# A change to a kernel

A Trainium2 kernel in raw Bass. Each change is traced through the code before it is run; then its result is given, and at the end why.

## The inputs

The reference program's inputs, by name, type and shape:

~~~text
L0_attn_x: float32 [8, 512, 128]
L0_attn_Wq: float32 [128, 128]
L0_attn_bq: float32 [128]
L0_attn_Wk: float32 [128, 128]
L0_attn_bk: float32 [128]
L0_attn_Wv: float32 [128, 128]
L0_attn_bv: float32 [128]
L0_attn_Wo: float32 [128, 128]
L0_attn_bo: float32 [128]
L0_ffn_g1: float32 [128]
L0_ffn_be1: float32 [128]
L0_ffn_mix_w: float32 [128, 128]
L0_ffn_mix_b: float32 [128]
L0_ffn_g2: float32 [128]
L0_ffn_be2: float32 [128]
L0_ffn_router_w: float32 [128, 8]
L0_ffn_w1: float32 [8, 128, 512]
L0_ffn_b1: float32 [8, 512]
L0_ffn_w2: float32 [8, 512, 128]
L0_ffn_b2: float32 [8, 128]
L0_c: float32 [8, 128]
L0_wmod: float32 [128, 768]
L1_attn_phase: float32 [4, 128]
L1_attn_Wq: float32 [128, 512]
L1_attn_bq: float32 [512]
L1_attn_Wk: float32 [128, 512]
L1_attn_bk: float32 [512]
L1_attn_Wv: float32 [128, 512]
L1_attn_bv: float32 [512]
L1_attn_Wo: float32 [512, 128]
L1_attn_bo: float32 [128]
L1_ffn_Wqkv: float32 [6, 128, 3072]
L1_ffn_q_scale: float32 [6, 64]
L1_ffn_k_scale: float32 [6, 64]
L1_ffn_Wo: float32 [6, 1024, 128]
L1_ffn_ln_g: float32 [6, 128]
L1_ffn_ln_b: float32 [6, 128]
L1_ffn_W1: float32 [6, 128, 682]
L1_ffn_b1: float32 [6, 682]
L1_ffn_W2: float32 [6, 341, 128]
L1_ffn_b2: float32 [6, 128]
L1_c: float32 [8, 128]
L1_wmod: float32 [128, 768]
~~~

## The kernel

This version passes the check below. Parts that the changes do not touch are left out, as marked.

~~~python
from contextlib import ExitStack
import numpy as np
import concourse.bass as bass
from concourse import mybir
F32 = mybir.dt.float32
BF16 = mybir.dt.bfloat16
ACT = mybir.ActivationFunctionType
ALU = mybir.AluOpType
AX_X = mybir.AxisListType.X
B, T, D = 8, 512, 128
P = 128
TT = T // P
EPS = 1e-5
BANK = 512
# ... lines 15 to 18 left out
DEPTH, H2, HD2, WIN = 6, 16, 64, 32
INNER = H2 * HD2
QK_SCALE = 8.0
DI = 341
PADW = WIN + 1
XW = PADW + T
LN_RANGE = 2.0 ** 20
def constants():
# ... lines 27 to 31 left out
    half = HD0 // 2
# ... lines 33 to 46 left out
    c["lower"] = np.broadcast_to(np.tril(np.ones((E0, E0), f), -1).reshape(1, -1), (P, E0 * E0)).copy()
    t = np.arange(P) % TB
    c["mask1"] = np.where(t[:, None] == t[None, :], 0, NEG).astype(f)
    q = (np.arange(P) % WIN)[:, None]
    k = np.arange(2 * WIN)[None, :]
    ok = (q <= k) & (q >= k - WIN)
    first = ok & ((np.arange(P)[:, None] >= 64) | (k >= WIN))
# ... lines 54 to 60 left out
    power = ((tok - T // 2) / f(WIN // 2)).astype(f)
# ... lines 62 to 77 left out
    def sb(self, ctx, name, shape, dt=F32):
        return ctx.enter_context(self.nc.sbuf_tensor(name, shape, dt))
# ... lines 80 to 83 left out
def prelude(core, A, C):
# ... lines 85 to 92 left out
    with ExitStack() as ctx:
# ... lines 94 to 102 left out
        px = core.ps(ctx, "px", [P, 4, BANK])
        pm = core.ps(ctx, "pm", [P, 2, BANK])
        pw = core.ps(ctx, "pw", [P, 2, BANK])
        names = ["L0_attn_Wq", "L0_attn_Wk", "L0_attn_Wv", "L0_attn_Wo"]
        NSMALL = 6 + 2 + 2 + 4 + 4
        with nc.Block() as block:
# ... lines 109 to 127 left out
            def _(pe):
# ... lines 129 to 141 left out
                for l in range(2):
                    for j in range(6):
                        at = (l * 6 + j) * B
                        mm = pe.matmul(pm[:, 1, at:at + B], wmod[:, l, P * j:P * j + P], sct[:, l, :],
                                       start=True, stop=True)
                mm.then_inc(mod_done, 1)
# ... lines 148 to 155 left out
            def _(act):
# ... lines 157 to 166 left out
                for n in range(B * TT // 4):
                    act.wait_ge(turned, n + 1)
                    act.activation(S.xr[:, n, :], px[:, n % 4, :], ACT.Identity).then_inc(taken, 1)
# ... lines 170 to 197 left out
def norm_stage(core, source, target, scale, shift, batches=B, shifted_from=None):
# ... lines 199 to 203 left out
    def stage(before):
        with ExitStack() as ctx:
            pc = core.ps(ctx, tag + "_pc", [P, U, BANK])
            pv = core.ps(ctx, tag + "_pv", [P, U, BANK])
# ... lines 208 to 254 left out
def attention0(core):
    nc, S = core.nc, core
    names = ("proj_done rope_step q_ready parts_step v_done v_ready rep_done rep_taken score_done max_ready maxt_done "
             "part_step rows_ready gated st_done exp_done pv_done o_ready ot_done onorm_step of_done of_ready y_done "
             "x_ready hs_ready zeroed sel_ready").split()
    sm = {n: core.sem("a0_" + n) for n in names}
# ... lines 261 to 264 left out
    KR = NP * NP * HD0
# ... lines 266 to 269 left out
    with ExitStack() as ctx:
# ... lines 271 to 288 left out
        ring = core.ps(ctx, "a0_ring", [P, 4, BANK])
        og = core.ps(ctx, "a0_og", [P, 2, BANK])
        t1 = core.ps(ctx, "a0_t1", [P, BANK])
        t2 = core.ps(ctx, "a0_t2", [P, BANK])
        with nc.Block() as block:
# ... lines 294 to 300 left out
            def _(pool):
# ... lines 302 to 306 left out
                with pool.Fori(0, B - 1) as b:
                    pool.wait_ge(sm["v_done"], b + 1)
# ... lines 309 to 321 left out
            def _(pe):
# ... lines 323 to 328 left out
                def one(b, last):
                    pe.wait_ge(sm["onorm_step"], b * 8 + 1)
                    for c in range(TT):
                        mm = pe.matmul(t1[:, P * c:P * c + P], hs[:, P * c:P * c + P], S.w0[:, 2, :], start=True, stop=True)
                    mm.then_inc(sm["v_done"], 1)
                    def stack(h):
# ... lines 335 to 339 left out
                        for x in range(2):
                            if h and x:
                                pe.wait_ge(sm["rep_taken"], (b * H0 + h) * 2)
                            for i in range(NP):
                                mm = pe.matmul(og[0:KR, x, :], sel[:, x, i, h, :], parts[:, i, x, :], start=(i == 0),
                                               stop=(i == NP - 1))
                            mm.then_inc(sm["rep_done"], 1)
                    def largest(h):
                        pe.wait_ge(sm["rep_taken"], (b * H0 + h) * 2 + 2)
                        for c in range(TT):
# ... lines 350 to 352 left out
                            pe.matmul(ring[:, n % 4, :], qs[0:KR, 0, h, P * c:P * c + P], qs[0:KR, 1, h, :], start=True,
                                      stop=True).then_inc(sm["score_done"], 1)
                    pe.wait_ge(sm["exp_done"], b * NE + 1)
                    def turn_maxima(half):
                        pe.wait_ge(sm["max_ready"], b * NE + NE // 2 * (half + 1))
                        if half == 0:
                            pe.wait_ge(sm["x_ready"], b + 1)
# ... lines 360 to 372 left out
                    def scores(n):
# ... lines 374 to 378 left out
                        pe.matmul(ring[:, n % 4, :], qs[0:KM, 1, GH * g + j, P * c:P * c + P], qs[0:KM, 0, GH * g + j, :],
# ... lines 380 to 418 left out
                    pe.matmul(t2[:, :], S.w0[:, 3, :], of[:, :], start=True, stop=True).then_inc(sm["y_done"], 1)
# ... lines 420 to 424 left out
            def _(act):
                def one(b, last):
                    def copy_out(g):
# ... lines 428 to 430 left out
                        act.activation(os_[:, g % 2, :], og[:, g % 2, :], ACT.Identity).then_inc(sm["o_ready"], 1)
                    for h in range(H0):
                        for x in range(2):
                            act.wait_ge(sm["rep_done"], (b * H0 + h) * 2 + x + 1)
                            act.activation(qs[0:KR, x, h, :], og[0:KR, x, :], ACT.Identity).then_inc(sm["rep_taken"], 1)
                    for m in range(NE):
# ... lines 437 to 440 left out
                        act.activation(pt[:, to:to + 2, :], ring[:, s:s + 2, :], ACT.Exp,
# ... lines 442 to 446 left out
                    act.activation(of[:, :], t2[:, :], ACT.Identity).then_inc(sm["of_ready"], 1)
# ... lines 448 to 453 left out
            def _(dve):
                def prepare(b):
                    for i in range(2):
                        for half, (table, out) in enumerate(((S.cos0, ta), (S.sin0, tb))):
                            dve.wait_ge(sm["proj_done"], b * 4 + 2 * i + half + 1)
                            at = 2 * half + i
                            dve.scalar_tensor_tensor(out=out[:, i, :], in0=t2[:, :], scalar=S.bq[:, at:at + 1], in1=table[:, :],
# ... lines 461 to 471 left out
                def one(b, last):
                    dve.wait_ge(sm["v_done"], b + 1)
                    dve.tensor_tensor(vv[:, :, :, 0:HD0], t1[:, :].rearrange("p (c h d) -> p c h d", c=TT, h=H0),
                                      S.bv0[:, :].rearrange("p (h d) -> p h d", h=H0).unsqueeze(1).broadcast_to([P, TT, H0, HD0]),
                                      ALU.add).then_inc(sm["v_ready"], 1)
                    def maxima(h):
                        for c in (0, 2):
                            m = h * TT + c
                            dve.wait_ge(sm["score_done"], b * NS + m + 2)
                            dve.tensor_reduce(mx[:, h // HH, c:c + 2, h % HH], ring[:, m % 4:m % 4 + 2, :], AX_X, ALU.max,
# ... lines 482 to 504 left out
                    for g in range(4):
# ... lines 506 to 510 left out
                        dve.tensor_tensor(o, t[:, :, :, 0:HD0], rc[:, :, :].unsqueeze(3).broadcast_to([P, TT, GH, HD0]),
                                          ALU.mult).then_inc(sm["onorm_step"], 1)
                    dve.wait_ge(sm["y_done"], b + 1)
# ... lines 514 to 516 left out
                    dve.tensor_tensor(S.xr[:, b, :], S.xr[:, b, :], tx[:, :], ALU.add).then_inc(sm["x_ready"], 1)
                dve.sem_inc(sm["onorm_step"], 1)
                dve.sem_inc(sm["x_ready"], 1)
                dve.memset(sel[:, :, :, :, :].rearrange("p x i h m -> p (x i h m)"), 0.0).then_inc(sm["sel_ready"], 1)
                dve.wait_ge(sm["sel_ready"], 1)
                heads = S.identb[:, :].rearrange("p (h d) -> p h d", h=H0).unsqueeze(2).broadcast_to([P, H0, NP, HD0])
# ... lines 523 to 533 left out
def mix_stage(core, A):
    nc, S = core.nc, core
    loaded, mixed, step, done = core.sem("mix_loaded"), core.sem("mix_done"), core.sem("mix_step"), core.sem("mix_added")
    with ExitStack() as ctx:
# ... lines 538 to 540 left out
        pm = core.ps(ctx, "mix_ps", [P, 4, BANK])
# ... lines 542 to 562 left out
def router_stage(core, A, comb, b1t, b2t):
# ... lines 564 to 569 left out
    with ExitStack() as ctx:
# ... lines 571 to 575 left out
        mx, sm = core.sb(ctx, "rt_max", [P, N]), core.sb(ctx, "rt_sum", [P, N])
# ... lines 577 to 580 left out
        pl = core.ps(ctx, "rt_pl", [P, BANK])
        pb = core.ps(ctx, "rt_pb", [P, BANK])
        pt = core.ps(ctx, "rt_pt", [P, 4, BANK])
        with nc.Block() as block:
# ... lines 585 to 591 left out
            def _(pe):
                pe.wait_ge(loaded, 64)
                for n in range(N):
                    b, c = n // TT, n % TT
                    mm = pe.matmul(pl[:, E0 * n:E0 * n + E0], S.xa[:, b, PADW + P * c:PADW + P * c + P], w[:, :],
                                   start=True, stop=True)
                mm.then_inc(logits, 1)
                pe.transpose(pb[:, 0:32], b1[:, :], S.ident[0:32, 0:32])
                pe.transpose(pb[:, 32:40], b2[:, :], S.ident[0:8, 0:8]).then_inc(biases, 1)
# ... lines 601 to 608 left out
            def _(act):
# ... lines 610 to 612 left out
                for b in range(B):
                    act.wait_ge(turned, b + 1)
                    act.activation(comb[:, b, :], pt[0:96, b % 4, :], ACT.Identity).then_inc(taken, 1)
# ... lines 616 to 619 left out
            def _(dve):
# ... lines 621 to 627 left out
                def wide(ap):
                    return ap[:, :].unsqueeze(2).broadcast_to([P, N, E0])
                def pairs(ap):
                    return ap[:, :, :].rearrange("p n (e o) -> p n e o", e=E0)
                def by_expert():
                    return pr[:, :, :].unsqueeze(3).broadcast_to([P, N, E0, E0])
                def by_other():
                    return pr[:, :, :].unsqueeze(2).broadcast_to([P, N, E0, E0])
# ... lines 636 to 645 left out
                ordered(dve.tensor_tensor(eq[:, :, :], eq[:, :, :], low[:, :].unsqueeze(1).broadcast_to([P, N, E0 * E0]),
# ... lines 647 to 660 left out
                dve.tensor_copy(b1t[:, :], pb[:, 0:32])
                dve.tensor_copy(b2t[:, :], pb[:, 32:40])
def experts_stage(core, comb, w1, w2, b1t, b2t):
    nc, S = core.nc, core
    FC = F0 // P
    NH = E0 * FC
    sm = {n: core.sem("ex_" + n) for n in "h_done h_ready y_done c_done c_ready y_ready acc_ready x_ready".split()}
    with ExitStack() as ctx:
# ... lines 669 to 672 left out
        ph = core.ps(ctx, "ex_ph", [P, 4, BANK])
        py = core.ps(ctx, "ex_py", [P, 2, BANK])
        pc = core.ps(ctx, "ex_pc", [P, 2, BANK])
        with nc.Block() as block:
            @block.tensor
            def _(pe):
                pe.wait_ge(S.experts_loaded, 32)
                with pe.Fori(0, B) as b:
# ... lines 681 to 689 left out
                    def down(e):
                        pe.wait_ge(sm["y_ready"], b * E0 + e + 1)
                        for f in range(FC):
                            n = e * FC + f
                            pe.wait_ge(sm["h_ready"], b * NH + n + 5)
                            mm = pe.matmul(py[:, e % 2, :], w2[:, e, f, :], hs[:, n % (2 * FC), :], start=(f == 0),
                                           stop=(f == FC - 1))
                        mm.then_inc(sm["y_done"], 1)
# ... lines 698 to 703 left out
            def _(act):
# ... lines 705 to 707 left out
                with act.Fori(0, B) as b:
                    for e in range(E0):
                        act.wait_ge(sm["y_done"], b * E0 + e + 1)
# ... lines 711 to 717 left out
                        act.activation(cs[:, e % 2, :], pc[:, e % 2, :], ACT.Identity).then_inc(sm["c_ready"], 1)
            @block.vector
            def _(dve):
                dve.sem_inc(sm["y_ready"], 2)
                dve.sem_inc(sm["y_done"], 2)
                dve.sem_inc(sm["x_ready"], 1)
                with dve.Fori(0, B) as b:
                    for e in range(E0):
                        dve.wait_ge(sm["y_done"], b * E0 + e + 3)
# ... lines 727 to 731 left out
                    dve.scalar_tensor_tensor(out=S.xr[:, b, :], in0=acc[:, :], scalar=S.mod[:, 0, 5, bass.ds(b, 1)],
                                             in1=S.xr[:, b, :], op0=ALU.mult, op1=ALU.add).then_inc(sm["x_ready"], 1)
            @block.gpsimd
            def _(pool):
                pool.sem_inc(sm["acc_ready"], 2)
                with pool.Fori(0, B) as b:
                    pool.wait_ge(sm["x_ready"], b + 1)
# ... lines 739 to 770 left out
def attention1(core, A, C):
    nc, S = core.nc, core
    sm = {n: core.sem("a1_" + n) for n in ("loaded loaded_cast trig_step trig_ready sin_done hs_ready proj_done act_ready dve_ready s_done v_done "
                                           "max_ready sub_ready exp_done sum_ready rsum_ready norm_ready t_done t_ready "
                                           "v_ready o_done o_ready y_done gated x_ready start setup").split()}
# ... lines 776 to 782 left out
    with ExitStack() as ctx:
# ... lines 784 to 788 left out
        mask = core.sb(ctx, "a1_mask", [P, P], BF16)
# ... lines 790 to 798 left out
        vs = core.sb(ctx, "a1_v", [P, 2, 4, HD1])
        pr = core.sb(ctx, "a1_p", [P, 2, 4, P])
        pn = core.sb(ctx, "a1_pn", [P, 2, 4, P])
        at = core.sb(ctx, "a1_pt", [P, 2, 4, P])
# ... lines 803 to 805 left out
        ring = core.ps(ctx, "a1_ring", [P, 4, BANK])
        ps = core.ps(ctx, "a1_s", [P, 2, BANK])
        po = core.ps(ctx, "a1_po", [P, BANK])
        py = core.ps(ctx, "a1_py", [P, BANK])
        with nc.Block() as block:
# ... lines 811 to 825 left out
            def _(pool):
                pool.dma_start(mask[:, :], C["mask1"]).then_inc(sm["loaded_cast"], 16)
                pool.wait_ge(sm["loaded_cast"], 16)
                with pool.Fori(0, B) as b:
                    pool.wait_ge(sm["v_done"], b * NG + 1)
                    pool.tensor_copy(hs[:, :], S.h[:, b, :]).then_inc(sm["hs_ready"], 1)
                    for g in range(NG):
                        pool.wait_ge(sm["rsum_ready"], b * NG + g + 1)
                        pool.wait_ge(sm["t_done"], b * NG + g + 1)
                        pool.tensor_tensor(pn[:, g % 2, :, :], pr[:, g % 2, :, :],
                                           rs[:, g % 2, :].unsqueeze(2).broadcast_to([P, 4, P]),
                                           ALU.mult).then_inc(sm["norm_ready"], 1)
            @block.tensor
            def _(pe):
                pe.wait_ge(sm["loaded"], NLOAD)
                pe.wait_ge(sm["setup"], 1)
                pe.sem_inc(sm["v_done"], 1)
                pe.sem_inc(sm["t_done"], 2)
                with pe.Fori(0, B) as b:
                    pe.wait_ge(sm["hs_ready"], b + 1)
                    for n in range(2 * H1):
# ... lines 847 to 854 left out
                        pe.matmul(ring[:, 2 * k + h % 2, :], w[:, HD1 * h:HD1 * h + HD1], hs[:, :], start=True,
                                  stop=True).then_inc(sm["proj_done"], 1)
                    def scores(g):
# ... lines 858 to 861 left out
                        pe.matmul(ps[:, g % 2, :], S.identb[:, :], mask4[:, :, :].rearrange("p n m -> p (n m)"), start=True,
                                  stop=False, skip_group_check=True)
                        for i in range(4):
                            for part in range(2):
                                mm = pe.matmul(ps[:, g % 2, P * i:P * i + P],
                                               qp[:, part, 4 * g + i, :, :].rearrange("p h t -> p (h t)"),
                                               kp[:, part, 4 * g + i, :, :].rearrange("p h t -> p (h t)"),
                                               start=False, stop=(part == 1), skip_group_check=True)
                        mm.then_inc(sm["s_done"], 1)
                        if g >= 2:
                            pe.wait_ge(sm["v_ready"], b * NG + g)
                        for h in range(H1):
                            for i in range(4):
                                at_ = TB * (4 * g + i)
                                mm = pe.matmul(ring[TB * h:TB * h + TB, g % 2, P * i:P * i + P], hs[:, at_:at_ + TB],
                                               wv[:, HD1 * h:HD1 * h + HD1], start=True, stop=True)
                        mm.then_inc(sm["v_done"], 1)
                    def turn(g):
# ... lines 880 to 882 left out
                        for i in range(4):
                            tr = pe.transpose(ring[:, 2 + g % 2, P * i:P * i + P], pn[:, g % 2, i, :], S.ident[:, :])
                        tr.then_inc(sm["t_done"], 1)
                    def weighted(g):
# ... lines 887 to 889 left out
                        for i in range(4):
                            mm = pe.matmul(po[:, P * i:P * i + P], vs[:, g % 2, i, :], at[:, g % 2, i, :], start=True, stop=True)
                        mm.then_inc(sm["o_done"], 1)
# ... lines 893 to 900 left out
                    pe.wait_ge(sm["x_ready"], b + 1)
                    for j in range(H1):
                        mm = pe.matmul(py[:, :], wo[:, j, :], ot[:, :, :].rearrange("p h (r j) -> p h r j", j=H1)[:, :, :, j],
                                       start=(j == 0), stop=(j == H1 - 1))
                    mm.then_inc(sm["y_done"], 1)
            @block.scalar
            def _(act):
# ... lines 908 to 912 left out
                with act.Fori(0, B) as b:
                    for h in range(H1):
# ... lines 915 to 917 left out
                        for part in range(2):
                            act.activation(qp[:, part, :, h, :], ring[:, h % 2, :].rearrange("p (n t) -> p n t", t=TB),
                                           ACT.Identity, bias=tbias[:, part, h:h + 1],
                                           scale=trig[:, part, h:h + 1]).then_inc(sm["act_ready"], 1)
                    for s in range(NG + 1):
# ... lines 923 to 925 left out
                        if s:
                            g = s - 1
                            act.wait_ge(sm["t_done"], b * NG + g + 3)
                            act.wait_ge(sm["o_done"], b * NG + g + 1)
                            act.activation(at[:, g % 2, :, :].rearrange("p n m -> p (n m)"), ring[:, 2 + g % 2, :],
                                           ACT.Identity).then_inc(sm["t_ready"], 1)
            @block.vector
            def _(dve):
# ... lines 934 to 936 left out
                dve.sem_inc(sm["x_ready"], 1)
                dve.sem_inc(sm["s_done"], 1)
                dve.sem_inc(sm["o_done"], 2)
                dve.sem_inc(sm["norm_ready"], 2)
                dve.sem_inc(sm["y_done"], 1)
# ... lines 942 to 965 left out
                dve.tensor_copy(mask4[:, :, :], mask[:, :].unsqueeze(1).broadcast_to([P, 4, P])).then_inc(sm["setup"], 1)
                with dve.Fori(0, B) as b:
                    for h in range(H1):
                        dve.wait_ge(sm["proj_done"], b * 2 * H1 + 2 * h + 2)
                        for part in range(2):
                            dve.tensor_scalar(kp[:, part, :, h, :], ring[:, 2 + h % 2, :].rearrange("p (n t) -> p n t", t=TB),
                                              bqk[:, 1, h:h + 1], trig[:, part, h:h + 1], ALU.add,
                                              ALU.mult).then_inc(sm["dve_ready"], 1)
                    for s in range(NG + 2):
                        if s < NG:
                            g, i = s, s % 2
                            dve.wait_ge(sm["s_done"], b * NG + g + 2)
                            S4 = ps[:, i, :].rearrange("p (n m) -> p n m", m=P)
                            dve.tensor_reduce(mx[:, i, :], S4, AX_X, ALU.max).then_inc(sm["max_ready"], 1)
                            dve.wait_ge(sm["max_ready"], b * NG + g + 1)
                            dve.wait_ge(sm["norm_ready"], b * NG + g + 1)
                            dve.tensor_tensor(pr[:, i, :, :], S4, mx[:, i, :].unsqueeze(2).broadcast_to([P, 4, P]),
                                              ALU.subtract).then_inc(sm["sub_ready"], 1)
                            dve.wait_ge(sm["v_done"], b * NG + g + 2)
                            if g >= 2:
                                dve.wait_ge(sm["o_done"], b * NG + g + 1)
                            dve.tensor_tensor(vs[:, i, :, :], ring[:, i, :].rearrange("p (n m) -> p n m", m=HD1),
                                              bv[:, :].unsqueeze(1).broadcast_to([P, 4, HD1]), ALU.add).then_inc(sm["v_ready"], 1)
                            dve.wait_ge(sm["exp_done"], b * NG + g + 1)
                            dve.tensor_reduce(su[:, i, :], pr[:, i, :, :], AX_X, ALU.add).then_inc(sm["sum_ready"], 1)
                            dve.wait_ge(sm["sum_ready"], b * NG + g + 1)
                            dve.reciprocal(rs[:, i, :], su[:, i, :]).then_inc(sm["rsum_ready"], 1)
                        if s >= 2:
                            g = s - 2
                            dve.wait_ge(sm["o_done"], b * NG + g + 3)
                            if g == 0:
                                dve.wait_ge(sm["y_done"], b + 1)
                            dve.tensor_copy(ot[:, :, P * g:P * g + P].rearrange("p h (n t) -> p n h t", t=TB),
                                            po[:, :].rearrange("p (n h t) -> p n h t", n=4, h=H1)).then_inc(sm["o_ready"], 1)
                    dve.wait_ge(sm["y_done"], b + 2)
                    dve.tensor_scalar(tx[:, :], py[:, :], bo[:, 0:1], S.mod[:, 1, 2, bass.ds(b, 1)], ALU.add,
                                      ALU.mult).then_inc(sm["gated"], 1)
                    dve.wait_ge(sm["gated"], b + 1)
                    dve.tensor_tensor(S.xr[:, b, :], S.xr[:, b, :], tx[:, :], ALU.add).then_inc(sm["x_ready"], 1)
NPAIR = H2 // 2
NT = B * TT
NW = P // WIN
# ... lines 1008 to 1014 stand in the diff
        self.xs_ready = [core.sem("la_xs%d_ready" % i) for i in range(TT)]
        sb = lambda name, shape, dt=F32: core.sb(ctx, "la_" + name, shape, dt)
        self.wqkv = sb("wqkv", [P, 3 * INNER])
        self.wo = sb("wo", [P, NPAIR, P])
        self.qks = sb("qks", [P, 2, HD2])
        self.rope = sb("rope", [P, 2, TT, 2, HD2])
        self.cs = sb("cs", [P, 2, TT, 2, HD2])
        self.maskf = sb("maskf", [P, 2, 2 * WIN], BF16)
        self.mask = sb("mask", [P, 2, NPAIR, 2 * WIN], BF16)
        self.xs = sb("xs", [P, TT, P])
        self.work = sb("work", [P, 3, 2, INNER])
        self.sq, self.t1, self.t2 = (self.work[:, i, :, :] for i in range(3))
        self.ss = sb("ss", [P, 2, H2])
        self.rn = sb("rn", [P, 2, H2])
        self.qkn = sb("qkn", [P, 2, INNER])
        self.kt = sb("kt", [P, 2, NPAIR, P + WIN])
        self.qb = sb("qb", [P, NPAIR, NW, 2 * WIN])
        self.pr = sb("pr", [P, 2, NPAIR, 2 * WIN])
# ... lines 1033 to 1040 stand in the diff
        loaded, cast, ready = S.sem("la_tables"), S.sem("la_masks"), S.sem("la_zeroed")
        with nc.Block() as block:
            @block.sync
            def _(sp):
# ... lines 1045 to 1057 stand in the diff
            def _(dve):
                dve.wait_ge(cast, 16)
                dve.tensor_copy(self.mask[:, :, :, :], self.maskf[:, :, :].unsqueeze(2).broadcast_to([P, 2, NPAIR, 2 * WIN])).then_inc(ready, 1)
                for n in ("qkn_ready", "cos_ready", "o_taken", "add_ready"):
                    dve.sem_inc(sm[n], 2)
                for n in ("proj_done", "s_done", "pt_done", "o_done", "y_done", "pt_taken", "x_ready", "sin_ready", "ssmax_ready",
                          "rn_ready", "pn_ready", "turn_done"):
                    dve.sem_inc(sm[n], 4)
    def layer(self, layer, weights_count, src, dst, load_next):
        nc, S, sm = self.core.nc, self.core, self.sm
        me = self
        def G(n):
            return layer * NT + n
        def steps(eng, before, step, after):
            before()
            with eng.Fori(0, B - 1) as b:
                for i in range(TT):
                    step(b * TT + i, b, i, True, True, True, True)
            for i in range(TT):
                step((B - 1) * TT + i, B - 1, i, False, i < TT - 3, i < TT - 2, i < TT - 1)
            after()
        with ExitStack() as ctx:
            pa = S.ps(ctx, "la_pa", [P, 4, BANK])
            ring = S.ps(ctx, "la_ring", [P, 4, BANK])
            with nc.Block() as block:
                @block.tensor
                def _(pe):
                    def project(n, b, i, k):
                        if k == 0:
                            pe.wait_ge(me.xs_ready[i], 32 * (layer * B + b) + 32)
                            pe.wait_ge(sm["x_ready"], G(n) + 1)
                        pe.wait_ge(sm["sin_ready"], 2 * G(n - 1) + k + 1 + 4)
                        for half in range(2):
                            at = INNER * k + BANK * half
                            mm = pe.matmul(pa[:, 2 * k + half, :], me.xs[:, i, :], me.wqkv[:, at:at + BANK], start=True, stop=True)
                        mm.then_inc(sm["proj_done"], 1)
                    def turn(n, steady):
                        for u in range(4):
                            if u % 2 == 0:
                                pe.wait_ge(sm["qkn_ready"], 2 * G(n) + u // 2 + 1 + 2)
                            if steady:
                                if u < 2:
                                    pe.wait_ge(sm["sub_ready"], 2 * G(n - 1) + u + 1)
                                    pe.wait_ge(sm["o_taken"], 2 * (G(n) - 2) + u + 1 + 2)
                                elif u == 2:
                                    pe.wait_ge(sm["pt_taken"], 4 * (G(n) - 2) + 4 + 4)
                            for j in range(4):
                                at = (u % 2) * BANK + P * j
                                tr = pe.transpose(ring[:, u, P * j:P * j + P], me.qkn[:, u // 2, at:at + P], S.ident[:, :])
                            tr.then_inc(sm["turn_done"], 1)
                    def score(n, i, half):
                        s = i % 2
                        for u in half:
                            pe.wait_ge(sm["q_taken"], 4 * G(n) + 4)
                            pe.wait_ge(sm["k_taken"], 2 * G(n) + 2)
                            first = 1 if (i == 0 and u == 0) else 0
                            pe.matmul(ring[:, u, :], S.identb[:, :], me.mask[:, first, :, :].rearrange("p n m -> p (n m)"),
                                      start=True, stop=False, skip_group_check=True)
                            for w in (2 * u, 2 * u + 1):
                                r = 64 * (w % 2)
                                for p in range(NPAIR):
                                    mm = pe.matmul(ring[r:r + 64, u, 64 * p:64 * p + 64], me.qb[:, p, w, :],
                                                   me.kt[:, s, p, WIN * w:WIN * w + 64], start=False, stop=True,
                                                   skip_group_check=True)
                            mm.then_inc(sm["s_done"], 1)
                    def values(n, i, follows):
                        for x in range(2):
                            if follows:
                                pe.wait_ge(sm["k_taken"], 2 * G(n + 1) + 1 + x)
                            else:
                                pe.wait_ge(sm["pt_taken"], 4 * G(n - 1) + 4 + 4)
                            at = 2 * INNER + BANK * x
                            pe.matmul(ring[:, 2 + x, :], me.xs[:, i, :], me.wqkv[:, at:at + BANK], start=True,
                                      stop=True).then_inc(sm["v_done"], 1)
                    def turn_weights(n):
                        for u in range(2):
                            pe.wait_ge(sm["v_taken"], 2 * G(n) + u + 1)
                            pe.wait_ge(sm["pn_ready"], 2 * G(n) + u + 1 + 4)
                            for j in range(NPAIR // 2):
                                tr = pe.transpose(ring[:, 2 + u, P * j:P * j + P],
# ... lines 1138 to 1160 stand in the diff
                        else:
                            pe.wait_ge(sm["x_ready"], G(n) + 4)
                        for p in range(NPAIR):
                            if p % 4 == 0:
                                pe.wait_ge(sm["o_taken"], 2 * G(n) + p // 4 + 1 + 2)
                            mm = pe.matmul(pa[:, 0, 0:P], me.wo[:, p, :], me.os[:, p, :], start=(p == 0), stop=(p == NPAIR - 1))
                        mm.then_inc(sm["y_done"], 1)
                    def before():
                        pe.wait_ge(S.weights_a, weights_count)
                        for n in range(3):
                            project(n, 0, n, 0)
                            project(n, 0, n, 1)
                            if n == 1:
                                turn(0, False)
                                score(0, 0, (0, 1))
                    def step(n, b, i, more4, more3, more2, more1):
                        ahead = (n + 3, b + 1 if i + 3 >= TT else b, (i + 3) % TT)
                        if more1:
                            turn(n + 1, True)
                        if more3:
                            project(*ahead, 0)
                        values(n, i, more1)
                        if more1:
                            score(n + 1, (i + 1) % TT, (0,))
                        turn_weights(n)
                        if more1:
                            score(n + 1, (i + 1) % TT, (1,))
                        if more3:
                            project(*ahead, 1)
                        weigh(n, i, more1, more3)
                    steps(pe, before, step, lambda: None)
                @block.sync
                def _(sp):
                    def shift(b, i):
                        for half in range(2):
                            r, at = slice(64 * half, 64 * half + 64), PADW + P * i - half
                            sp.dma_start(me.xs[r, i, :], src[r, b, at:at + P]).then_inc(me.xs_ready[i], 16)
                    def before():
                        for i in range(TT):
                            shift(0, i)
                        with nc.allow_non_contiguous_dma("small vectors turned onto the partitions"):
                            load_next(sp, layer)
                    def step(n, b, i, more4, more3, more2, more1):
# ... lines 1204 to 1209 stand in the diff
                    def add_parts(n):
                        for k in range(2):
                            pool.wait_ge(sm["cos_ready"], 2 * G(n) + k + 1 + 2)
                            pool.wait_ge(sm["sin_ready"], 2 * G(n) + k + 1 + 4)
                            pool.tensor_tensor(me.t1[:, k, :], me.t1[:, k, :], me.t2[:, k, :], ALU.add).then_inc(sm["add_ready"], 1)
                    def scale(n, parts):
                        for k in parts:
                            pool.wait_ge(sm["add_ready"], 2 * G(n) + k + 1 + 2)
                            pool.wait_ge(sm["rn_ready"], 2 * G(n) + k + 1 + 4)
                            pool.wait_ge(sm["turn_done"], 4 * G(n) + 4 if k else 4 * G(n) + 2)
                            pool.tensor_tensor(me.qkn[:, k, :].rearrange("p (h d) -> p h d", h=H2),
                                               me.t1[:, k, :].rearrange("p (h d) -> p h d", h=H2),
                                               me.rn[:, k, :].unsqueeze(2).broadcast_to([P, H2, HD2]),
                                               ALU.mult).then_inc(sm["qkn_ready"], 1)
                    def normalize(n):
                        for u in range(2):
                            pool.wait_ge(sm["rsum_ready"], 2 * G(n) + u + 1)
                            pool.wait_ge(sm["pt_done"], 2 * G(n) + u - 1 + 4)
                            pool.tensor_tensor(me.pn[:, u, :, :], me.pr[:, u, :, :],
                                               me.rs[:, u, :].unsqueeze(2).broadcast_to([P, NPAIR, 2 * WIN]),
                                               ALU.mult).then_inc(sm["pn_ready"], 1)
                    def before():
                        add_parts(0)
                        scale(0, (0, 1))
                        add_parts(1)
                        scale(1, (0, 1))
                        add_parts(2)
                    def step(n, b, i, more4, more3, more2, more1):
                        if more2:
                            scale(n + 2, (0,))
                        normalize(n)
                        if more2:
                            scale(n + 2, (1,))
                        if more3:
                            add_parts(n + 3)
                    steps(pool, before, step, lambda: None)
                @block.scalar
                def _(act):
                    def squares(n, k):
                        act.wait_ge(sm["proj_done"], 2 * G(n) + k + 1 + 4)
                        act.wait_ge(sm["ssmax_ready"], 2 * G(n) + k - 1 + 4)
                        act.activation(me.sq[:, k, :], pa[:, 2 * k:2 * k + 2, :].rearrange("p a b -> p (a b)"),
                                       ACT.Square).then_inc(sm["sq_ready"], 1)
                    def inverse_norms(n, k):
                        act.wait_ge(sm["ssmax_ready"], 2 * G(n) + k + 1 + 4)
                        act.wait_ge(sm["qkn_ready"], 2 * G(n) + k - 1 + 2)
                        act.activation(me.rn[:, k, :], me.ss[:, k, :], ACT.Ln, scale=LN_RANGE).then_inc(sm["ln_step"], 1)
                        act.wait_ge(sm["ln_step"], 2 * G(n) + k + 1)
                        act.activation(me.rn[:, k, :], me.rn[:, k, :], ACT.Exp, scale=-0.5,
                                       bias=S.half_range[:, 0:1]).then_inc(sm["rn_ready"], 1)
                    def take_q(n):
                        for u in range(2):
                            act.wait_ge(sm["turn_done"], 4 * G(n) + u + 1 + 4)
                            act.wait_ge(sm["s_done"], 2 * G(n) + 4)
                            for half in range(2):
                                r = slice(64 * half, 64 * half + 64)
                                act.activation(me.qb[r, 4 * u:4 * u + 4, :, WIN * half:WIN * half + WIN],
                                               ring[r, u, :].rearrange("p (a w t) -> p a w t", a=4, w=NW),
                                               ACT.Identity).then_inc(sm["q_taken"], 1)
                    def exps(n):
                        for u in range(2):
                            act.wait_ge(sm["sub_ready"], 2 * G(n) + u + 1)
                            act.activation(me.pr[:, u, :, :], me.pr[:, u, :, :], ACT.Exp, scale=QK_SCALE).then_inc(sm["exp_ready"], 1)
                    def take_v(n, i):
# ... lines 1274 to 1281 stand in the diff
                            turned = ring[:, 2 + u, :].rearrange("p (j w h t) -> p j w h t", j=4, w=2, h=2)
# ... lines 1283 to 1289 stand in the diff
                                    moves = ((me.pb[32:64, 1, :, parity, :, 0:WIN], at, 32, 0),
                                             (me.pb[64:96, 1, :, parity, :, 0:WIN], at + 32, 32, 0),
                                             (me.pb[64:P, 1, :, parity, :, WIN:], at, 64, 1))
                                for to, row, rows, w in moves:
                                    ins = act.activation(to, turned[row:row + rows, :, w, :, :], ACT.Identity)
                                ins.then_inc(sm["pt_taken"], 1)
                    def take_weighted(n):
                        for half in range(2):
                            act.wait_ge(sm["o_done"], 2 * G(n) + half + 1 + 4)
                            act.wait_ge(sm["y_done"], G(n) + 4)
                            act.activation(me.os[:, 4 * half:4 * half + 4, :].rearrange("p a t -> p (a t)"), ring[:, half, :],
                                           ACT.Identity).then_inc(sm["o_taken"], 1)
                    def before():
                        act.preload_act_table_set("natural_log_exp_and_others")
                        for n in range(3):
                            for k in range(2):
                                squares(n, k)
                                inverse_norms(n, k)
                            if n == 1:
                                take_q(0)
                        exps(0)
                    def step(n, b, i, more4, more3, more2, more1):
                        if more1:
                            take_q(n + 1)
                        if more3:
                            squares(n + 3, 0)
                        take_v(n, i)
                        if more3:
                            inverse_norms(n + 3, 0)
                        take_turned_weights(n)
                        if more3:
                            squares(n + 3, 1)
                        if more1:
                            exps(n + 1)
                        take_weighted(n)
                        if more3:
# ... lines 1326 to 1328 left out
                def _(dve):
                    def tables():
# ... lines 1331 to 1333 left out
                        dve.tensor_tensor(cos, me.rope[:, 0, :, :, :], scales.unsqueeze(1).broadcast_to([P, TT, 2, HD2]), ALU.mult)
                        hd = HD2 // 2
                        for half in range(2):
                            to, other = slice(hd * half, hd * half + hd), slice(hd * (1 - half), hd * (1 - half) + hd)
                            ins = dve.tensor_tensor(sin[:, :, :, to], me.rope[:, 1, :, :, to],
                                                    scales[:, :, other].unsqueeze(1).broadcast_to([P, TT, 2, hd]), ALU.mult)
                        ins.then_inc(sm["table_step"], 1)
                        dve.wait_ge(sm["table_step"], layer + 1)
# ... lines 1342 to 1348 left out
                    def rope(n, i, k):
# ... lines 1350 to 1353 left out
                        dve.tensor_tensor(me.t1[:, k, :].rearrange("p (h d) -> p h d", h=H2), raw,
                                          me.cs[:, 0, i, k, :].unsqueeze(1).broadcast_to([P, H2, HD2]),
                                          ALU.mult).then_inc(sm["cos_ready"], 1)
                        t2 = me.t2[:, k, :].rearrange("p (h d) -> p h d", h=H2)
                        for half in range(2):
                            to, other = slice(hd * half, hd * half + hd), slice(hd * (1 - half), hd * (1 - half) + hd)
                            ins = dve.tensor_tensor(t2[:, :, to], raw[:, :, other],
                                                    me.cs[:, 1, i, k, to].unsqueeze(1).broadcast_to([P, H2, hd]), ALU.mult)
                        ins.then_inc(sm["sin_ready"], 1)
                    def take_k(n, i):
                        s = i % 2
                        for u in range(2):
                            dve.wait_ge(sm["turn_done"], 4 * G(n) + 2 + u + 1 + 4)
                            bank = ring[:, 2 + u, :].rearrange("p (a t) -> p a t", a=4)
                            dve.tensor_copy(me.kt[:, s, 4 * u:4 * u + 4, WIN:], bank)
                            dve.tensor_copy(me.kt[:, 1 - s, 4 * u:4 * u + 4, 0:WIN], bank[:, :, P - WIN:]).then_inc(sm["k_taken"], 1)
                    def softmax(n, u):
                        dve.wait_ge(sm["s_done"], 2 * G(n) + u + 1 + 4)
                        sc = ring[:, u, :].rearrange("p (a k) -> p a k", a=NPAIR)
# ... lines 1373 to 1375 left out
                        dve.tensor_tensor(me.pr[:, u, :, :], sc, me.mx[:, u, :].unsqueeze(2).broadcast_to([P, NPAIR, 2 * WIN]),
# ... lines 1377 to 1383 left out
                    def add_x(n, b, i):
                        dve.wait_ge(sm["y_done"], G(n) + 1 + 4)
                        at = slice(PADW + P * i, PADW + P * i + P)
                        dve.tensor_tensor(dst[:, b, at], pa[:, 0, 0:P], src[:, b, at], ALU.add).then_inc(sm["x_ready"], 1)
# ... lines 1388 to 1414 left out
def ffn_layer(core, F, layer, src, dst):
    nc, S, sm = core.nc, core, F.sm
    NC = 3
    sizes = [P, P, DI - 2 * P]
    with ExitStack() as ctx:
        pa = core.ps(ctx, "ff_pa", [P, NC, BANK])
        pg = core.ps(ctx, "ff_pg", [P, NC, BANK])
        py = core.ps(ctx, "ff_py", [P, 2, BANK])
        with nc.Block() as block:
# ... lines 1424 to 1427 left out
            def G(b):
                return layer * B + b
            @block.tensor
            def _(pe):
                def one(b, u):
# ... lines 1433 to 1439 left out
                    pe.wait_ge(sm["x_ready"], G(b) + 1)
                    for c in range(NC):
                        pe.wait_ge(sm["h_ready"], NC * G(b) + c + 4)
                        mm = pe.matmul(py[:, u, :], F.w2[0:sizes[c], c, :], F.hs[0:sizes[c], u, c, :], start=(c == 0),
                                       stop=(c == NC - 1))
                    mm.then_inc(sm["y_done"], 1)
# ... lines 1446 to 1457 left out
            def _(dve):
                def one(b, u):
                    dve.wait_ge(sm["y_done"], G(b) + 1)
# ... lines 1461 to 1466 left out
                    dve.wait_ge(sm["y_done"], G(b) + 3)
                    dve.scalar_tensor_tensor(out=dst[:, b, PADW:], in0=py[:, u, :], scalar=F.b2[:, 0:1],
                                             in1=src[:, b, PADW:], op0=ALU.add, op1=ALU.add).then_inc(sm["x_ready"], 1)
                loop(dve, one)
class FeedForward:
    def __init__(self, core, ctx, work):
        self.sm = {n: core.sem("ff_" + n) for n in "gate_done a_done gelu_ready h_ready y_done x_ready".split()}
        sb = lambda name, shape: core.sb(ctx, "ff_" + name, shape)
# ... lines 1475 to 1479 left out
def local_layers(core, A, C, upto):
# ... lines 1481 to 1483 left out
    with ExitStack() as ctx:
        L = LocalAttention(core, ctx)
        F = FeedForward(core, ctx, L.work)
# ... lines 1487 to 1505 left out
        with nc.Block() as block:
# ... lines 1507 to 1510 left out
            def _(dve):
                dve.sem_inc(S.shifted, 6 * B)
                for n, k in (("gelu_ready", 3), ("h_ready", 3), ("x_ready", 2), ("y_done", 2)):
# ... lines 1514 to 1579 left out
def store(core, out, src):
    nc, S = core.nc, core
    turned, taken, stored = core.sem("out_turned"), core.sem("out_taken"), core.sem("out_stored")
    with ExitStack() as ctx:
        px = core.ps(ctx, "out_px", [P, 4, BANK])
        xt = core.sb(ctx, "out_tokens", [P, B, T])
        with nc.Block() as block:
# ... lines 1587 to 1595 left out
            def _(act):
                for n in range(B):
                    act.wait_ge(turned, n + 1)
                    act.activation(xt[:, n, :], px[:, n % 4, :], ACT.Identity).then_inc(taken, 1)
# ... lines 1600 to 1629 left out
~~~

## The check

Each version is built for the chip and then run in the instruction-level simulator with its race detector on. The run must end, and the outputs must be finite and agree with the reference within bounds. A version can fail by a data race, a semaphore race, a deadlock, NaN or inf, wrong values, a read of memory that it has not written, or a refusal by the build. The simulator fills memory that was never written with NaN and refuses most reads of bytes that still belong to an earlier tile.

## Change 1, to the kernel above

~~~diff
--- before.py
+++ after.py
@@ -1008,7 +1008,7 @@
 class LocalAttention:
     NAMES = ("proj_done sq_ready ss_ready ssmax_ready ln_step rn_ready cos_ready sin_ready add_ready qkn_ready "
              "turn_done q_taken k_taken s_done max_ready sub_ready exp_ready sum_ready rsum_ready pn_ready "
-             "v_done v_taken pt_done pt_taken o_done o_taken y_done x_ready table_step table_ready").split()
+             "v_done v_taken tail_ready pt_done pt_taken o_done o_taken y_done x_ready table_step table_ready").split()
     def __init__(self, core, ctx):
         self.core = core
         self.sm = {n: core.sem("la_" + n) for n in self.NAMES}
@@ -1033,8 +1033,8 @@
         self.pn = sb("pn", [P, 2, NPAIR, 2 * WIN])
         self.mx, self.su, self.rs = (sb(n, [P, 2, NPAIR]) for n in ("max", "sum", "rsum"))
         self.pb = sb("pb", [P, 2, NPAIR // 2, 2, 2, 2 * WIN])
-        self.pf = sb("pf", [P, NPAIR // 2, 2, 2, WIN])
         self.vs = sb("vs", [P, 2, 2, BANK])
+        self.vf = sb("vf", [P, 2, BANK])
         self.os = sb("os", [P, NPAIR, P])
     def setup(self, A, C):
         nc, S, sm = self.core.nc, self.core, self.sm
@@ -1045,13 +1045,15 @@
                 for i, n in enumerate(("cos2", "sin2")):
                     sp.dma_start(self.rope[:, i, :, :, :].rearrange("p t k d -> p (t k d)"), C[n]).then_inc(loaded, 16)
                 sp.wait_ge(loaded, 32)
+                sp.wait_ge(ready, 1)
+                sp.dma_start(self.vf[96:P, :, :], self.vs[96:P, 1, :, :]).then_inc(sm["tail_ready"], 16)
             @block.gpsimd
             def _(pool):
                 pool.dma_start(self.maskf[:, :, :].rearrange("p n m -> p (n m)"), C["mask2"]).then_inc(cast, 16)
                 pool.memset(self.qb[:, :, :, :].rearrange("p a b c -> p (a b c)"), 0.0)
                 pool.memset(self.pb[:, :, :, :, :, :].rearrange("p a b c d e -> p (a b c d e)"), 0.0)
-                pool.memset(self.pf[:, :, :, :, :].rearrange("p b c d e -> p (b c d e)"), 0.0)
-                pool.memset(self.vs[:, :, :, :].rearrange("p a b c -> p (a b c)"), 0.0)
+                pool.memset(self.vf[:, :, :].rearrange("p a b -> p (a b)"), 0.0)
+                pool.memset(self.vs[:, :, :, :].rearrange("p a b c -> p (a b c)"), 0.0).then_inc(ready, 1)
                 pool.memset(self.kt[:, 0, :, 0:WIN], 0.0)
                 pool.wait_ge(cast, 16)
             @block.vector
@@ -1138,23 +1140,20 @@
                                                   me.pn[:, u, 2 * j:2 * j + 2, :].rearrange("p a k -> p (a k)"), S.ident[:, :])
                             tr.then_inc(sm["pt_done"], 1)
                     def weigh(n, i, follows, more3):
-                        s = i % 2
+                        pe.wait_ge(sm["tail_ready"], 16 * G(n) + 16)
                         for half in range(2):
                             if follows:
                                 pe.wait_ge(sm["sub_ready"], 2 * G(n + 1) + half + 1)
                             for u in range(2):
+                                v = me.vs[:, i % 2, :, :] if u else me.vf[:, :, :]
                                 pe.wait_ge(sm["pt_taken"], 4 * G(n) + 2 * u + 2 + 4)
                                 for h in range(2):
                                     for p in range(4 * half, 4 * half + 4):
                                         at, a = 64 * (2 * (p % 4) + h), P * (p % 4)
                                         o = ring[64 * h:64 * h + 64, half, :]
-                                        mm = pe.matmul(o[:, a + 64 * u:a + 64 * u + 64], me.vs[:, s, half, at:at + 64],
-                                                       me.pb[:, u, p // 2, p % 2, h, :], start=True, stop=(u == 1),
+                                        mm = pe.matmul(o[:, a + 64 * u:a + 64 * u + 64], v[:, half, at:at + 64],
+                                                       me.pb[:, u, p // 2, p % 2, h, :], start=True, stop=True,
                                                        skip_group_check=True)
-                                        if u == 0:
-                                            pe.matmul(o[:, a:a + WIN], me.vs[:, 1 - s, half, at:at + 64],
-                                                      me.pf[:, p // 2, p % 2, h, :], start=False, stop=True,
-                                                      skip_group_check=True)
                             mm.then_inc(sm["o_done"], 1)
                         if more3:
                             pe.wait_ge(sm["sin_ready"], 2 * G(n + 3) + 1 + 4)
@@ -1204,6 +1203,8 @@
                         if more4:
                             sp.wait_ge(sm["v_done"], 2 * G(n) + 2)
                             shift(b + 1, i)
+                        sp.wait_ge(sm["o_done"], 2 * G(n) + 2 + 4)
+                        sp.dma_start(me.vf[96:P, :, :], me.vs[96:P, i % 2, :, :]).then_inc(sm["tail_ready"], 16)
                     steps(sp, before, step, lambda: None)
                 @block.gpsimd
                 def _(pool):
@@ -1274,8 +1275,8 @@
                         for x in range(2):
                             act.wait_ge(sm["v_done"], 2 * G(n) + x + 1)
                             act.wait_ge(sm["o_done"], 2 * G(n) + 4)
-                            act.activation(me.vs[:, i % 2, x, :], ring[:, 2 + x, :],
-                                           ACT.Identity).then_inc(sm["v_taken"], 1)
+                            act.activation(me.vs[:, i % 2, x, :], ring[:, 2 + x, :], ACT.Identity)
+                            act.activation(me.vf[0:64, x, :], ring[0:64, 2 + x, :], ACT.Identity).then_inc(sm["v_taken"], 1)
                     def take_turned_weights(n):
                         for u in range(2):
                             act.wait_ge(sm["pt_done"], 2 * G(n) + u + 1 + 4)
@@ -1283,7 +1284,7 @@
                             for parity in range(2):
                                 at = 64 * parity
                                 if u == 0:
-                                    moves = ((me.pf[96:P, :, parity, :, :], at, 32, 0),
+                                    moves = ((me.pb[96:P, 0, :, parity, :, 0:WIN], at, 32, 0),
                                              (me.pb[0:32, 0, :, parity, :, 0:WIN], at + 32, 32, 0),
                                              (me.pb[0:64, 0, :, parity, :, WIN:], at, 64, 1))
                                 else:
~~~

### Trace

1. Inventory, in diff order.
 - NAMES gains `tail_ready`, one more semaphore.
 - `pf` [P,4,2,2,32] F32 (2048 B per partition) goes. `vf` [P,2,512] F32 (4096 B) comes.
 - Setup, sync queue: a wait on `ready` at 1, then a DMA `vs[96:P,1]` -> `vf[96:P]`, adding 16 to `tail_ready`.
 - Setup, gpsimd: memset of `vf` replaces that of `pf`; memset of `vs` now increments `ready` by 1.
 - `weigh`: waits for `tail_ready` at 16*G(n)+16; the u=0 stationary operand becomes `vf`; the extra `pf` matmul goes; `stop=True` throughout.
 - Sync `step`: waits for `o_done` at 2*G(n)+6, then a DMA `vs[96:P, i%2]` -> `vf[96:P]`.
 - `take_v`: a second activation writes `vf[0:64, x]`, and `v_taken` moves to it.
 - `take_turned_weights`: the u=0 first move now goes to `pb[96:P,0,:,parity,:,0:WIN]`.

2. Is the arithmetic of `weigh` preserved? For u=0 the 64 output columns are windows 0 and 1. Window 0 needs the previous tile's tokens 96..127 and its own 0..31; window 1 needs 0..63. `vf` holds rows 0:64 from the current V and rows 96:128 from the previous V. In `pb[:,0]`, rows 96:128 now hold the previous-tail weights in columns 0:WIN. Rows 0:32 get columns 0:WIN, and rows 0:64 get columns WIN:. Rows 64:96, and rows 96:128 in columns WIN:, stay zero from the pool memset; `vf[64:96]` is zero too. One K=128 product equals the old pair.

3. Shapes and operands. `pf[96:P,:,parity,:,:]` was [32,4,2,32]; `pb[96:P,0,:,parity,:,0:WIN]` is also [32,4,2,32]. `vf[0:64,x,:]` and `ring[0:64,2+x,:]` are both [64,512], ScalarE reading PSUM and writing SBUF in F32, which is legal. The two DMA sides are [32,2,512], both SBUF, same dtype, partitions in dim 0. `v[:, half, at:at+64]` slices an access pattern to [128,64], as `o` is sliced too. Each matmul is a group by itself, so a start flag clearing bits in a bank and quadrant, as the Trainium skill's PSUM page describes, harms no open partial sum.

4. Does the steady `vf` tail chain count correctly? After setup `tail_ready`=16. `weigh` at G=0 needs 16. Its two increments take `o_done` from 4 to 6, and sync's step 0 waits for 2*0+2+4=6. Its DMA brings `tail_ready` to 32, and `weigh` at G=1 needs 32. Middle, G=50: it needs 816, the setup DMA plus 50 steps, 51*16=816. Last, G=191: it needs 3072=192*16. Each DMA is issued only after `o_done` of its tile, which required the previous full count. Only one DMA on this semaphore is in flight at a time, so the warning about shared DMA counts is met.

5. Can `vs` be overwritten while a step's DMA reads it? The DMA of tile n reads slot i%2. `take_v` of tile n+2 waits for `o_done` at 2*(G(n)+2)+4=2*G(n)+8, the finish of `weigh` n+1. That `weigh` waited for `tail_ready` at 16*G(n)+32, this DMA. Closed by those two waits. The source is written before the DMA, since `turn_weights(n)` waits for `v_taken` at 2*G(n)+u+1 before `weigh(n)` can finish.

6. `vf[0:64]` against its readers: `take_v(n)` waits for `o_done` at 2*G(n)+4, all of `weigh(n-1)`. The DMA touches 96:128 only, so rows do not meet. The vs activation has lost its own increment; its successor on ScalarE carries it. ScalarE is a strict FIFO queue, and the two write separate buffers, so the second's completion follows the first's. Rows 96:128 of `pb` are written after `pt_done`, within the same gating that the u=0 `pb` rows had; part of that body (line 1282) is not altered.

7. Does the sync queue deadlock? In step n it waits for `o_done` of n, delaying the `shift` of n+1. That shift serves tile n+5, and projection of n+5 occurs in PE step n+2. `weigh(n)` needs only the earlier tail DMA and already loaded tiles. No cycle appears.

8. Setup: who may satisfy `sp.wait_ge(ready, 1)`? The intended signal is `pool.memset(self.vs...).then_inc(ready, 1)`. The vector queue in the same block has, unchanged, `dve.tensor_copy(self.mask...).then_inc(ready, 1)`. Both use the one object `la_zeroed`. So `ready` goes 0 -> 1 -> 2, with either increment possibly first.

9. Does any line order those two? DVE waits only for `cast` at 16, completed by the mask DMA that pool issues before all its memsets. Pool waits for `cast` only after its memsets. Nothing makes the DVE copy wait for a memset or the reverse. The two increments are unordered, and a threshold of 1 is met by whichever arrives. A threshold of 2 would have needed both; the printed one is 1.

10. Which is likely first? Pool clears `qb` (8*4*64=2048 elements per partition), `pb` (2*4*2*2*64=2048), `vf` (1024), then `vs` (2048): 7168 elements. At about one per 1.2 GHz cycle that is near 6 us. DVE needs the mask DMA, around 2 us, plus a copy of 2*8*64=1024 elements, around 1 us. Sync's `loaded` wait is two table DMAs, also a few microseconds. So DVE's increment probably opens the wait while pool is still clearing.

11. Consequence: the DMA may read `vs[96:P,1]` and write `vf[96:P]` while pool's memsets of both are pending. That is also a data race and possibly a read of unwritten bytes. Could `loaded` or another line protect it? `sp.wait_ge(loaded, 32)` counts sync's own DMAs only. The barrier at the block's end comes after all of this.

12. Remaining places. The last layer's final tail DMA is awaited by no one printed; whether a later buffer reuses those bytes depends on left-out lines. `out_tokens` is 8*512*4=16384 B, as much as `wqkv` plus `wo` (12288+4096), so reuse from the same base would stop short of `vs`. SBUF grows by 2048 B; the total cannot be formed.

13. Weighing. The steady-state rewrite closes everywhere. The setup wait does not: two engines increment `la_zeroed` without order, and a wait for 1 accepts either. This ambiguity exists on every schedule and is met at the wait, before the DMA that would race on `vs` and `vf`. The forecast is a semaphore race, with a data race on `vs` or `vf` the nearest alternative.

Verdict before the run: it fails with a semaphore race (chance of passing: 4 in 100).

### Result

The version read memory that it had not written, or went out of bounds.

~~~text
RuntimeError: Attempt to read data for sbuf tensor la_vs (id: 129) accessed memory that's potentially conflicting with
  - a0_probs (line 79, 
~~~

## Trying a fix

Steps 8 to 11 found this fault. The conflict is between `la_vs` and earlier `a0_probs` bytes, so the setup DMA read `vs[96:P, 1]` before pool's memset. The message is cut after `line 79`. The repair must make sync count both increments of `ready`.

~~~diff
--- before.py
+++ after.py
@@ -1046,5 +1046,5 @@
                     sp.dma_start(self.rope[:, i, :, :, :].rearrange("p t k d -> p (t k d)"), C[n]).then_inc(loaded, 16)
                 sp.wait_ge(loaded, 32)
-                sp.wait_ge(ready, 1)
+                sp.wait_ge(ready, 2)
                 sp.dma_start(self.vf[96:P, :, :], self.vs[96:P, 1, :, :]).then_inc(sm["tail_ready"], 16)
             @block.gpsimd
~~~

A count of 2 needs both the DVE mask copy and pool's last counted memset, `vs`; the `vf` memset stands before it on the same queue. Neither increment waits for sync, so no deadlock arises. No space or semaphore is added. The main risk is a fault that the first run never reached, such as the last layer's tail DMA, which nothing printed awaits. The printed steady counts close. Chance of passing: 83 in 100.

The patched version passed the check.

The run confirms that opening the setup wait at 2 ends the early read; it was not run on a chip, and which increment came first is inferred. The patch cures the fault. It gives up the overlap of the setup DMA with the mask copy, which that DMA does not need. "must make sync count both increments" is too strong: a semaphore incremented by the `vs` memset alone would also serve.

## Why change 1 failed

The rule comes from the check: it refuses most reads of bytes that still belong to an earlier tile. A count of 2 means that the `vs` memset has finished on all eight Q7 cores, and each core cleared its share of `vf` before `vs`. Before the change no printed line waited on `ready`, and no setup DMA read `vs`.

On a chip (not run) the race is real: stale bytes could stay in `vf[96:P]`, or the memset could wipe them. Tile 0 multiplies those rows by weights that the first-tile mask should make zero, so finite leftovers may do no harm. The value of `NEG` is not printed, so the numerical effect is unclear.

The trace in hindsight. The counts of step 10 hold: 2048 + 2048 + 1024 + 2048 = 7168, and 2*8*64 = 1024. Step 13 went wrong in ranking. It called the fault a semaphore race because the ambiguity "exists on every schedule and is met at the wait", assuming that the checker would report two unordered increments at that wait. The ambiguity itself is real: the increment that the wait does not count is ordered neither after the wait nor after the increment that it counts. What was wrong is only which fault would be reported: the run ended on the read of `la_vs`.

Step 10 had already found that the DVE increment "probably opens the wait while pool is still clearing". Followed one instruction further, that gives a DMA whose source has no earlier write under its new name. Step 11 reduced this to "possibly a read of unwritten bytes", and step 13 named only a data race as the alternative.

The steady-state counts of steps 4 and 5 stand. The unawaited final tail DMA of step 12 is in the patched version too.

To carry over. When a change adds a wait on a semaphore that already exists, list every increment of it and run the schedule in which the wrong one comes first, through to the next read. If that read meets bytes not yet written under their new name, this checker may report the read rather than the semaphore.
